# A change to a kernel

A Trainium2 kernel in Tile for eight cores. Each change is traced through the code before it is run; then its result is given, and at the end why.

## The inputs

From the reference program:

~~~python
kernel_name = 'mk_adj_preln_d2_adj_128_641b36'
def setup_float32(seed: int = 0):
    np.random.seed(seed)
    _w = jnp.asarray
    def _rec_inputs():
        import jax
        import jax.numpy as jnp
        _gk = jax.random.key(0)
        x = -0.003407 + 1.001 * jax.random.normal(jax.random.fold_in(_gk, 1), (3327, 128), jnp.float32)
        _a = jax.random.bernoulli(jax.random.fold_in(_gk, 2), 0.00961827, (3327, 3327))
        _a = jnp.logical_or(_a, jnp.swapaxes(_a, -1, -2))
        _a = jnp.logical_or(_a, jnp.eye(3327, dtype=bool))
        _af = _a.astype(jnp.float32)
        _af = _af * jax.random.uniform(jax.random.fold_in(_gk, 3), (3327, 3327), jnp.float32, 0.05, 1)
        adj = _af
        return x, adj
    x, adj = _rec_inputs()
    def _L0_gnn_setup():
        import jax, jax.numpy as jnp
        import numpy as np
        N = 1024
        IN_DIM = 128
        OUT_DIM = 128
        HEADS = 4
        def _gatv2_head(x, A_shape, w1, w2, a, Wlin):
            x1 = x @ w1
            x2 = x @ w2
            E = jax.nn.leaky_relu(x1[:, None, :] + x2[None, :, :], negative_slope=0.01)
            s = E @ a
            s = jnp.tanh(s / 8.0) * 8.0
            s = jnp.exp(s) * A_shape
            s = s / jnp.sum(s, axis=-1, keepdims=True)
            out = s @ x @ Wlin.T
            return jax.nn.leaky_relu(out, negative_slope=0.01)
        key = jax.random.key(0)
        ks = jax.random.split(key, 7)
        x = jax.random.normal(ks[0], (N, IN_DIM), dtype=jnp.float32)
        A_shape = jax.random.uniform(ks[1], (N, N), dtype=jnp.float32)
        w1 = jax.random.normal(ks[2], (HEADS, IN_DIM, OUT_DIM), dtype=jnp.float32)
        w2 = jax.random.normal(ks[3], (HEADS, IN_DIM, OUT_DIM), dtype=jnp.float32)
        a = jax.random.normal(ks[4], (HEADS, OUT_DIM), dtype=jnp.float32)
        Wlin = jax.random.normal(ks[5], (HEADS, OUT_DIM, IN_DIM), dtype=jnp.float32) * (1.0 / np.sqrt(IN_DIM))
        w = jax.random.normal(ks[6], (OUT_DIM * HEADS, OUT_DIM), dtype=jnp.float32)
        return {'x': x, 'A_shape': A_shape, 'w1': w1, 'w2': w2, 'a': a, 'Wlin': Wlin, 'w': w}
    _L0_gnn_all = _L0_gnn_setup()
    _L0_gnn_in = {k: v for k, v in _L0_gnn_all.items() if k in ('w1', 'w2', 'a', 'Wlin', 'w', )}
    del _L0_gnn_all
    def _L1_gnn_setup():
        import jax, jax.numpy as jnp
        import numpy as np
        N = 8192
        IN_DIM = 128
        OUT_DIM = 128
        EDGE_P = 0.002
        key = jax.random.key(0)
        k1, k2, k3, k4 = jax.random.split(key, 4)
        H = jax.random.normal(k1, (N, IN_DIM), dtype=jnp.float32)
        A = (jax.random.uniform(k2, (N, N)) < EDGE_P).astype(jnp.float32)
        limit = np.sqrt(6.0 / (IN_DIM + OUT_DIM)).astype(np.float32)
        W = jax.random.uniform(k3, (OUT_DIM, IN_DIM), minval=-limit, maxval=limit, dtype=jnp.float32)
        bound = 1.0 / np.sqrt(IN_DIM)
        b = jax.random.uniform(k4, (OUT_DIM,), minval=-bound, maxval=bound, dtype=jnp.float32)
        return {'H': H, 'A': A, 'W': W, 'b': b}
    _L1_gnn_all = _L1_gnn_setup()
    _L1_gnn_in = {k: v for k, v in _L1_gnn_all.items() if k in ('W', 'b', )}
    del _L1_gnn_all
    return {
        "x": x,
        "adj": adj,
        "L0_gnn_w1": _L0_gnn_in["w1"],
        "L0_gnn_w2": _L0_gnn_in["w2"],
        "L0_gnn_a": _L0_gnn_in["a"],
        "L0_gnn_Wlin": _L0_gnn_in["Wlin"],
        "L0_gnn_w": _L0_gnn_in["w"],
        "L1_gnn_W": _L1_gnn_in["W"],
        "L1_gnn_b": _L1_gnn_in["b"],
    }
def setup_inputs():
    return {k: jnp.asarray(v).astype(jnp.bfloat16) for k, v in setup_float32(0).items()}
~~~

## The kernel

This version passes the check below.

~~~python
import numpy as np
import ml_dtypes
import concourse.bass as bass
from concourse import mybir
dt = mybir.dt
OP = mybir.AluOpType
AF = mybir.ActivationFunctionType
E = mybir.EngineType
BF = dt.bfloat16
F32 = dt.float32
PSUM = bass.MemoryType.PSUM
N = 3327
D = 128
H = 4
C = 104
NB = 32
R = 416
RT = 4
NP = 13
EPS = 1e-5
ALPHA = 0.01
SEG = 13
NSEG = 8
CAP = 64
NF = 56
WX = H * D
HB = D + 2
ZE = 3 * D + 2
HW = RT * HB + RT * H
def input_shard_spec():
    return {}
def bc(ap, axis, n):
    ap = ap.unsqueeze(axis)
    shape = list(ap.shape)
    shape[axis] = n
    return ap.broadcast_to(shape)
def kernel(tc, ins, outs):
    nc = tc.nc
    x, adj = ins["x"], ins["adj"]
    out = outs[0]
    pid = nc.partition_id()
    start = nc.snap(pid * R - ((pid + 7) // 8), min_val=0, max_val=N - R)
    ident_d = nc.inline_tensor(np.eye(128).astype(ml_dtypes.bfloat16), name="ident_c")
    wt = np.zeros((C, 248), np.float32)
    for p in range(C):
        wt[p, 120 + p // SEG] = 2.0 ** (p % SEG)
    wt_d = nc.inline_tensor(wt.astype(ml_dtypes.bfloat16), name="wt_c")
    mkd = nc.dram_tensor("mkd", [2 * NP * NB, NSEG * 16], F32)
    x1d = nc.dram_tensor("x1d", [R, WX], BF)
    p1d = nc.dram_tensor("p1d", [R, NB * H], BF)
    lst = nc.dram_tensor("lst", [NP, 2, NB * 2 * CAP], BF)
    with tc.tile_pool(name="keep", bufs=1) as K:
        ident = K.tile([128, 128], BF, name="ident")
        AT = K.tile([C, RT, 8, R], BF, name="AT")
        HG = K.tile([128, 8, HW], BF, name="HG")
        hTo = K.tile([128, R], BF, name="hTo")
        xo = K.tile([C, RT, D], BF, name="xo")
        w1 = K.tile([128, H, D], BF, name="w1")
        w2 = K.tile([128, H, D], BF, name="w2")
        aT = K.tile([128, H], BF, name="aT")
        a2 = K.tile([128, H, 4, 4, 2, H], BF, name="a2")
        wlT = K.tile([128, H, D], BF, name="wlT")
        wo = K.tile([128, H, D], BF, name="wo")
        wgT = K.tile([128, D], BF, name="wgT")
        brow = K.tile([1, D], BF, name="brow")
        ones = K.tile([128, 128], BF, name="ones")
        onef = K.tile([128, 1], F32, name="onef")
        dinv = K.tile([C, RT], F32, name="dinv")
        nnz = K.tile([1, 1], F32, name="nnz")
        flag = K.tile([1, 1], dt.int32, name="flag")
        cnt = K.tile([128, 2 * 4], F32, name="cnt")
        prow = K.tile([128, 1], F32, name="prow")
        idk = K.tile([128, 128], F32, name="idk")
        numT = K.tile([128, H, R], BF, name="numT")
        identf = K.tile([128, 128], F32, name="identf")
        dinvB = K.tile([128, R], F32, name="dinvB")
        xn = K.tile([C, RT, D], F32, name="xn")
        zs = K.tile([128, RT * D + 2], BF, name="zs")
        za = K.tile([128, 8, ZE], BF, name="za")
        mh = K.tile([C, RT], F32, name="mh")
        Q = dict(ident=ident, ones=ones, xo=xo, wlT=wlT, wo=wo, wgT=wgT, brow=brow, dinv=dinv, numT=numT, xn=xn, zs=zs, mh=mh)
        with tc.tile_pool(name="xsp", bufs=1) as X, tc.tile_pool(name="lst", bufs=1) as Z:
            XS = [X.tile([128, RT, 8, WX], BF, name=f"xs{v}") for v in range(2)]
            OH0 = X.tile([128, NB, 2, CAP], BF, name="OH0")
            PL = [X.tile([128, 2, NB, H], BF, name=f"pl{v}") for v in range(2)]
            with tc.manual_schedule(engines={E.PE, E.Activation, E.DVE, E.Pool, E.SP}):
                ed = Edges(tc, Z, locals())
                with (tc.tile_pool(name="pro", bufs=1) as P,
                      tc.tile_pool(name="prop", bufs=2, space=PSUM) as PP):
                    prologue(tc, ins, start, P, PP, ed, locals())
                edge_scores(tc, ed, locals())
        fl = nc.values_load(flag[0:1, 0:1], min_val=0, max_val=1)
        with tc.If(fl != 0, label="dense"):
            dense_scores(tc, ident, AT, HG, hTo, w1, w2, aT, numT, Q)
            send_ahead(tc, za, zs)
        layer_tail(tc, out, ident, identf, AT, dinvB, xn, zs, za)
def zcol(t):
    return t * D + (ZE - 3 * D) * (t == RT - 1)
def row_tile(nc, P, psum, Q, t):
    i = slice(t * C, t * C + C)
    G = {}
    def tile(shape, d, name):
        return P.tile(shape, d, name="rt_" + name)
    def heads():
        G["po"] = psum([128, H, C], F32)
        for h in range(H):
            nc.tensor.matmul(G["po"][:, h, :], Q["wlT"][:, h, :], Q["numT"][:, h, i], start=True, stop=True)
    def leaky():
        zl = tile([128, H, C], F32, "zl")
        G["lh"] = tile([128, H, C], BF, "lh")
        nc.scalar.mul(zl[:], G["po"][:], ALPHA)
        nc.vector.tensor_tensor(G["lh"][:], G["po"][:], zl[:], OP.max)
    def concat():
        G["px"] = psum([C, D], F32)
        for h in range(H):
            nc.tensor.matmul(G["px"][:], G["lh"][:, h, :], Q["wo"][:, h, :], start=(h == 0), stop=(h == H - 1))
    def stats():
        xn = Q["xn"][:, t, :]
        st, mv = tile([C, 6], F32, "st"), tile([C, 2], F32, "mv")
        ve, rs, nm = [tile([C, 1], F32, n) for n in ("ve", "rs", "nm")]
        G.update(rs=rs, nm=nm)
        nc.vector.tensor_tensor(xn, G["px"][:], Q["xo"][:, t, :], OP.add)
        nc.vector.bn_stats(st[:], xn)
        nc.vector.bn_aggr(mv[:], st[:])
        nc.vector.tensor_scalar(ve[:], mv[:, 1:2], EPS, None, OP.add)
        nc.gpsimd.tensor_tensor(rs[:], ve[:], Q["mh"][:, 0:1], OP.pow)
        nc.vector.scalar_tensor_tensor(nm[:], mv[:, 0:1], -1.0, rs[:], OP.mult, OP.mult)
    def norm():
        G["h2"] = tile([C, D], BF, "h2")
        nc.scalar.activation(G["h2"][:], Q["xn"][:, t, :], AF.Relu, bias=G["nm"][:], scale=G["rs"][:])
    def turn():
        ps = psum([128, C], BF)
        G["h2T"] = tile([128, C], BF, "h2T")
        nc.tensor.transpose(ps[:], G["h2"][:], Q["ident"][0:C, 0:C])
        nc.vector.tensor_copy(G["h2T"][:], ps[:])
    def out():
        ph = psum([C, D], F32)
        nc.tensor.matmul(ph[:], G["h2T"][:], Q["wgT"][:], start=True, stop=False)
        nc.tensor.matmul(ph[:], Q["ones"][0:1, 0:C], Q["brow"][:], start=False, stop=True)
        nc.scalar.activation(Q["zs"][0:C, zcol(t):zcol(t) + D], ph[:], AF.Copy, scale=Q["dinv"][:, t:t + 1])
    return [(0.0, heads), (0.3, leaky), (2.2, concat), (2.4, stats), (4.6, norm), (6.2, turn), (7.6, out)]
def hrow(HG, b, n=D):
    t, r = b // 8, b % 8
    return HG[0:C, r, t * HB:t * HB + n]
def first(b):
    return (b % 8) * R + (b // 8) * C
def lin_in(nc, PL, p1d, ip):
    for w in range(2):
        a = ip * 32 + w * 16
        nc.sync.dma_start(out=PL[ip % 2][C:C + 16, w].rearrange("p b h -> p (b h)"), in_=p1d[a:a + 16, :])
def x_rows(nc, XS, x1d, ip, g):
    for w in range(2):
        a = ip * 32 + w * 16
        nc.sync.dma_start(out=XS[w][C:C + 16, g, :, :], in_=bc(x1d[a:a + 16, :], 1, 8))
def prologue(tc, ins, start, P, PP, ed, v):
    nc = tc.nc
    x, adj = ins["x"], ins["adj"]
    (ident, AT, HG, hTo, xo, w1, w2, aT, a2, wlT, wo, wgT, brow, ones, onef, dinv, nnz, prow, idk, XS, PL, cnt) = [
        v[k] for k in "ident AT HG hTo xo w1 w2 aT a2 wlT wo wgT brow ones onef dinv nnz prow idk XS PL cnt".split()]
    identf, dinvB, zs, mh = v["identf"], v["dinvB"], v["zs"], v["mh"]
    mkd, x1d, p1d, OH0 = v["mkd"], v["x1d"], v["p1d"], v["OH0"]
    An = P.tile([C, RT, NB * C], BF, name="An")
    idle = P.tile([128, 640], BF, name="idle")
    nc.vector.memset(idle[:], 0.0)
    nc.vector.memset(An[:, :, R:R + 1], 0.0)
    rows = adj[bass.ds(start, R), :].rearrange("(t p) c -> p t c", p=C)
    wt = P.tile([C, 248], BF, name="wt")
    an = P.tile([H, D], BF, name="an")
    wln = P.tile([128, H + 1, D], BF, name="wln")
    nc.sync.dma_start(out=xo[:], in_=x[bass.ds(start, R), :].rearrange("(t p) d -> p t d", p=C))
    nc.scalar.dma_start(out=ident[:], in_=v["ident_d"][:, :])
    nc.scalar.dma_start(out=an[:], in_=ins["L0_gnn_a"][:, :])
    nc.sync.dma_start(out=An[:, :, 0:R], in_=rows[:, :, 0:R])
    nc.scalar.dma_start(out=w2[:], in_=ins["L0_gnn_w2"][:, :, :].rearrange("h d f -> d h f"))
    nc.scalar.dma_start(out=wt[:], in_=v["wt_d"][:, :])
    nc.sync.dma_start(out=An[:, :, R + 1:2 * R], in_=rows[:, :, R:2 * R - 1])
    for q in range(1, 4):
        nc.sync.dma_start(out=An[:, :, 2 * R * q:2 * R * (q + 1)], in_=rows[:, :, 2 * R * q - 1:2 * R * (q + 1) - 1])
    nc.sync.dma_start(out=w1[:], in_=ins["L0_gnn_w1"][:, :, :].rearrange("h d f -> d h f"))
    nc.sync.dma_start(out=wln[:, 0:H, :], in_=ins["L0_gnn_Wlin"][:, :, :].rearrange("h o d -> o h d"))
    nc.sync.dma_start(out=wln[:, H, :], in_=ins["L1_gnn_W"][:, :])
    nc.sync.dma_start(out=wo[:], in_=ins["L0_gnn_w"][:, :].rearrange("(h o) f -> o h f", o=D))
    nc.sync.dma_start(out=brow[:], in_=ins["L1_gnn_b"][:].unsqueeze(0))
    pay = P.tile([128, RT, WX], BF, name="pay")
    pah = P.tile([128, HW], BF, name="pah")
    nc.gpsimd.memset(pah[:], 1.0)
    nc.gpsimd.memset(a2[:], 0.0)
    nc.gpsimd.memset(zs[96:, :], 0.0)
    nc.gpsimd.memset(zs[0:96, 3 * D:ZE], 0.0)
    nc.gpsimd.iota(prow[:], [[0, 1]], base=0, channel_multiplier=1, allow_small_or_imprecise_dtypes=True)
    nc.gpsimd.iota(idk[:], [[1, 128]], base=0, channel_multiplier=0, allow_small_or_imprecise_dtypes=True)
    nc.vector.memset(ones[:], 1.0)
    nc.vector.memset(onef[:], 1.0)
    nc.vector.memset(cnt[:], 0.0)
    nc.vector.memset(mh[:], -0.5)
    nc.vector.memset(pay[96:, :, :], 0.0)
    nc.vector.tensor_scalar(idk[:], idk[:], float(2 ** SEG), None, OP.mult)
    def spin(n):
        for k in range(n):
            pw = PP.tile([128, 512], F32, name="px2")
            nc.tensor.matmul(pw[:], idle[:, 0:128], idle[:, 128:], start=True, stop=True)
    spin(6)
    ps = PP.tile([128, H], BF, name="ptr", tag="pt", bufs=3)
    nc.tensor.transpose(ps[:], an[:], ident[0:H, 0:H])
    nc.scalar.copy(aT[:], ps[:])
    spin(2)
    wa = P.tile([128, 2, H], BF, name="wa")
    def linear(u, w):
        ps = PP.tile([128, H, D], BF, name="ptr", tag="pt", bufs=3)
        for h in range(H):
            nc.tensor.transpose(ps[:, h, :], w[:, h, :], ident[:])
        wT = P.tile([128, H, D], BF, name="wT", bufs=2)
        nc.scalar.copy(wT[:], ps[:])
        if u:
            spin(2)
        pa = PP.tile([128, H], F32, name="pq", bufs=1)
        for h in range(H):
            nc.tensor.matmul(pa[:, h:h + 1], wT[:, h, :], aT[:, h:h + 1], start=True, stop=True)
        nc.scalar.mul(wa[:, u, :], pa[:], ALPHA)
    linear(1, w2)
    spin(1)
    st = P.tile([C, RT, 6], F32, name="st")
    mv = P.tile([C, RT, 2], F32, name="mv")
    rs, ve, nm = [P.tile([C, RT], F32, name=n) for n in ("rs", "ve", "nm")]
    ho = P.tile([C, RT, D], BF, name="ho")
    for t in range(RT):
        nc.vector.bn_stats(st[:, t, :], xo[:, t, :])
    for t in range(RT):
        nc.vector.bn_aggr(mv[:, t, :], st[:, t, :])
    nc.vector.tensor_scalar(ve[:], mv[:, :, 1], EPS, None, OP.add)
    nc.gpsimd.tensor_tensor(rs[:], ve[:], mh[:], OP.pow)
    nc.vector.scalar_tensor_tensor(nm[:], mv[:, :, 0], -1.0, rs[:], OP.mult, OP.mult)
    for t in range(RT):
        nc.vector.tensor_scalar(ho[:, t, :], xo[:, t, :], rs[:, t:t + 1], nm[:, t:t + 1], OP.mult, OP.add)
    nc.vector.tensor_scalar(ho[:], ho[:], 0.0, None, OP.max)
    nc.gpsimd.tensor_copy(pah[0:C, 0:RT * HB].rearrange("p (t d) -> p t d", d=HB)[:, :, 0:D], ho[:])
    mks = P.tile([128, 2, R], F32, name="mks")
    nzc = P.tile([C, 16], F32, name="nzc")
    pm = {}
    mk_of = {}
    def cols(q):
        r, half = q // 2, q % 2
        ps = PP.tile([C, 2, R], BF, name="pat", tag="pt", bufs=3)
        for k in range(2):
            for t in range(RT):
                c = first(16 * half + 8 * k + r)
                nc.tensor.transpose(ps[:, k, t * C:(t + 1) * C], An[:, t, c:c + C], ident[0:C, 0:C])
        dst = AT[:, 2 * half:2 * half + 2, r, :]
        if q % 4 == 3:
            nc.vector.tensor_copy(dst, ps[:])
        else:
            nc.scalar.copy(dst, ps[:])
        mk = mk_of[q] = P.tile([C, 2, R], BF, name="mk", bufs=6)
        nc.vector.tensor_scalar(mk[:], dst, 0.0, 0.0, OP.not_equal, OP.add, accum_out=nzc[:, q:q + 1])
    def masks(q):
        r, half = q // 2, q % 2
        if r == 0:
            pm[half] = PP.tile([128, R], F32, name="pm")
        for k in range(2):
            b = 8 * k + r
            o = 120 - 8 * b
            nc.tensor.matmul(pm[half][:], wt[:, o:o + 128], mk_of[q][:, k, :], start=(r == 0 and k == 0), stop=(r == 7 and k == 1))
        if r == 7:
            nc.vector.tensor_copy(mks[:, half, :], pm[half][:])
            mask_out(half, 0, 8)
    def mask_out(half, g0, g1):
        dst = bass.AP(mkd[:, :].tensor, (g0 * NB + half * 16) * NSEG * 16, [[16, 128], [NB * NSEG * 16, g1 - g0], [1, 16]])
        nc.sync.dma_start(out=dst, in_=mks[:, half, 16 * g0:16 * g1].rearrange("p (g i) -> p g i", i=16))
    x1 = P.tile([C, RT, WX], BF, name="x1")
    p1 = P.tile([C, RT, NB, H], BF, name="p1")
    def rows_t():
        ps = PP.tile([128, R], BF, name="ptr", tag="pt", bufs=3)
        for t in range(RT):
            nc.tensor.transpose(ps[:, t * C:(t + 1) * C], ho[:, t, :], ident[0:C, 0:C])
        nc.scalar.copy(hTo[:], ps[:])
    def lin_rows(u):
        pq = PP.tile([C, RT, H], F32, name="pq", bufs=1)
        for t in range(RT):
            nc.tensor.matmul(pq[:, t, :], hTo[:, t * C:(t + 1) * C], wa[:, u, :], start=True, stop=True)
        if u:
            nc.vector.tensor_copy(pah[0:C, RT * HB:], pq[:].rearrange("p t h -> p (t h)"))
        else:
            for t in range(RT):
                nc.vector.tensor_copy(p1[:, t, :, :], bc(pq[:, t, :], 1, NB))
            nc.sync.dma_start(out=p1d[:, :].rearrange("(t p) f -> p t f", p=C), in_=p1[:].rearrange("p t b h -> p t (b h)"))
    def x2_rows(t):
        pw = PP.tile([C, 512], F32, name="px2")
        nc.tensor.matmul(pw[:], hTo[:, t * C:(t + 1) * C], w2[:].rearrange("d h f -> d (h f)"), start=True, stop=True)
        if t % 2:
            nc.vector.tensor_copy(pay[0:C, t, :], pw[:])
        else:
            nc.scalar.copy(pay[0:C, t, :], pw[:])
    def x1_rows(t):
        pw = PP.tile([C, 512], F32, name="px2")
        nc.tensor.matmul(pw[:], hTo[:, t * C:(t + 1) * C], w1[:].rearrange("d h f -> d (h f)"), start=True, stop=True)
        nc.scalar.copy(x1[:, t, :], pw[:])
        if t == RT - 1:
            nc.sync.dma_start(out=x1d[:, :].rearrange("(t p) f -> p t f", p=C), in_=x1[:])
    LAG = 4
    for q in range(16 + LAG):
        if q < 16:
            cols(q)
        if q >= LAG:
            masks(q - LAG)
        if q == 3:
            rows_t()
        if q == 4:
            lin_rows(1)
        if q in (4, 5, 6, 7):
            x2_rows(q - 4)
    mk0, mk1 = ed.load([0]), ed.load([1])
    hold = P.tile([1, 1], F32, name="hold")
    linear(0, w1)
    for t in range(RT):
        x1_rows(t)
    lin_rows(0)
    for half in range(2):
        mask_out(half, 8, 2 * NP)
    with tc.collective(replica_groups=[list(range(8))], shared_outs=[XS[0][:], HG[:]], sems=RT + 1) as cc:
        def send(k):
            if k < RT:
                cc.remote_dma_broadcast_einops(XS[0][:, k], pay[:, k, :], remote_sem=cc.sems[k], repeat="R p f -> S p R f")
            else:
                cc.remote_dma_broadcast_einops(HG[:], pah[:], remote_sem=cc.sems[k], repeat="R p f -> S p R f")
        send(0)
        send(RT)
        nc.gpsimd.tensor_copy(hold[:], mk0[0:1, 0, 0:1])
        for k in range(1, RT):
            send(k)
        cc.wait_inc(cc.sems[0], 16, acquire=[XS[0][:, 0]])
        cc.wait_inc(cc.sems[RT], 16, acquire=[HG[:]])
        for k in range(1, RT):
            cc.wait_inc(cc.sems[k], 16, acquire=[XS[0][:, k]])
    def group0(b0, b1):
        for lo, hi, k in ((0, C, 0), (C, 128, 1)):
            nc.sync.dma_start(out=OH0[lo:hi, b0:b1].rearrange("p b v s -> p (b v s)"),
                              in_=ed.lst[0, k, b0 * 2 * CAP:b1 * 2 * CAP].partition_broadcast(hi - lo))
    def x_copy(k):
        nc.sync.dma_start(out=XS[1][0:C, k, :, :], in_=XS[0][0:C, k, :, :])
        x_rows(nc, XS, x1d, 0, k)
    x_copy(0)
    lin_in(nc, PL, p1d, 0)
    x_copy(1)
    for h in range(H):
        for k in range(4):
            nc.gpsimd.tensor_copy(a2[:, h, k, k, :, h], aT[:, h:h + 1].broadcast_to([128, 2]))
    ops, more = ed.compact("a", [0], mk0), ed.compact("b", [1], mk1)
    for k in range(len(ops) - 1):
        ops[k][1]()
        if 8 <= k:
            more.pop(0)[1]()
    nc.vector.tensor_copy(identf[:], ident[:])
    group0(0, 8)
    group0(8, 16)
    x_copy(2)
    group0(16, 24)
    x_copy(3)
    group0(24, 32)
    pdr = PP.tile([1, R], F32, name="pq", bufs=1)
    for b in range(NB):
        nc.tensor.matmul(pdr[:], ones[0:C, 0:1], AT[:, b // 8, b % 8, :], start=(b == 0), stop=(b == NB - 1))
    dgr = P.tile([1, R], F32, name="dgr")
    nc.scalar.copy(dgr[:], pdr[:])
    ps = PP.tile([128, (H + 1) * D], BF, name="ptr", tag="pt", bufs=3)
    for k in range(H + 1):
        nc.tensor.transpose(ps[:, k * D:(k + 1) * D], wln[:, k, :], ident[:])
    nc.scalar.copy(wlT[:].rearrange("p h d -> p (h d)"), ps[:, 0:H * D])
    nc.scalar.copy(wgT[:], ps[:, H * D:])
    pdeg = PP.tile([C, RT], F32, name="pm")
    for t in range(RT):
        nc.tensor.matmul(pdeg[:, t:t + 1], dgr[:, t * C:(t + 1) * C], onef[0:1], start=True, stop=True)
    nz1 = P.tile([C, 1], F32, name="nz1")
    nc.vector.reduce_sum(nz1[:], nzc[:], axis=mybir.AxisListType.X)
    pnz = PP.tile([1, 1], F32, name="pm")
    nc.tensor.matmul(pnz[:], nz1[:], onef[0:C], start=True, stop=True)
    nc.vector.tensor_copy(nnz[:], pnz[:])
    for u in range(2):
        for w in range(2):
            nc.vector.tensor_copy(PL[u][0:C, w].rearrange("p (t r) h -> p t r h", r=8),
                                  HG[0:C, :, RT * HB:].rearrange("p r (t h) -> p t r h", h=H))
    dg, pos, dp = [P.tile([C, RT], F32, name=n) for n in ("dg", "pos", "dp")]
    nc.vector.tensor_scalar(dg[:], pdeg[:], 1.0, None, OP.add)
    nc.vector.tensor_scalar(pos[:], dg[:], 0.0, None, OP.is_gt)
    nc.vector.tensor_tensor(dg[:], dg[:], pos[:], OP.mult)
    nc.vector.tensor_scalar(dp[:], pos[:], -1.0, 1.0, OP.mult, OP.add)
    nc.vector.tensor_tensor(dg[:], dg[:], dp[:], OP.add)
    nc.gpsimd.tensor_tensor(dp[:], dg[:], mh[:], OP.pow)
    nc.vector.tensor_tensor(dinv[:], dp[:], pos[:], OP.mult)
    ops[-1][1]()
    for _, op in more:
        op()
    d4 = P.tile([C, RT, 128], F32, name="d4")
    for t in range(RT):
        nc.vector.tensor_copy(d4[:, t, :], dinv[:, t:t + 1].broadcast_to([C, 128]))
    pdb = PP.tile([128, R], F32, name="pm")
    for t in range(RT):
        nc.tensor.matmul(pdb[:, t * C:(t + 1) * C], d4[:, t, :], identf[0:C, 0:C], start=True, stop=True)
    nc.scalar.copy(dinvB[:], pdb[:])
    for k in range(9):
        pw = PP.tile([128, 512], F32, name="px2")
        nc.tensor.matmul(pw[:], ed.ls[:, 0].rearrange("p v s -> p (v s)"), idle[:, 128:], start=True, stop=True)
class Edges:
    def __init__(self, tc, P, v):
        self.nc, self.P = tc.nc, P
        self.mkd, self.lst, self.idk, self.cnt = [v[k] for k in "mkd lst idk cnt".split()]
    @staticmethod
    def room(tl):
        return 2 if tl == [1] else len(tl)
    def load(self, tl):
        nc = self.nc
        n = self.room(tl)
        mk = self.P.tile([128, n, 128], F32, name="cmk%d" % n, bufs=2 if n == 1 else 1)
        for u, t in enumerate(tl):
            n = min(2, NP - 2 * t) * 64
            if n < 128:
                nc.vector.memset(mk[n:, u, :], 0.0)
            for q in range(n // 64):
                nc.sync.dma_start(out=mk[q * 64:q * 64 + 64, u, :],
                                  in_=self.mkd[128 * t + 64 * q:128 * t + 64 * q + 64, :].rearrange("(w b) m -> b w m", w=2))
        return mk[:, 0:len(tl)]
    def compact(self, key, tl, mk):
        nc, P = self.nc, self.P
        n = len(tl)
        i32 = dt.int32
        ops = []
        def TT(*a):
            ops.append((1, lambda: nc.vector.tensor_tensor(*a)))
        def TS(*a, **k):
            ops.append((1, lambda: nc.vector.tensor_scalar(*a, **k)))
        def STT(*a):
            ops.append((1, lambda: nc.vector.scalar_tensor_tensor(*a)))
        def CP(*a):
            ops.append((1, lambda: nc.vector.tensor_copy(*a)))
        def MAX(*a):
            ops.append((3, lambda: nc.vector.max(*a)))
        def REP(*a):
            ops.append((3, lambda: nc.vector.match_replace(*a)))
        def T(s, shape, d=F32):
            m = self.room(tl)
            return P.tile([128, m] + shape, d, name=s + key + str(m))[:, 0:n]
        F, CF, K2, d16, mf, p2, rem = [T(s, [NF]) for s in "F CF K2 d16 mf p2 rem".split()]
        ki, eb = T("ki", [NF], i32), T("eb", [NF], i32)
        Y, X2, FC = T("Y", [6, 16]), T("X2", [16]), T("FC", [CAP])
        ky = T("ky", [128])
        STT(ky[:], mk[:], 0.0, bc(self.idk[:], 1, n), OP.is_gt, OP.mult)
        TT(ky[:], ky[:], mk[:], OP.add)
        for r in range(NF // 8):
            for u in range(n):
                MAX(F[:, u, 8 * r:8 * r + 8], ky[:, u, :])
            if r + 1 < NF // 8:
                for u in range(n):
                    REP(ky[:, u, :], F[:, u, 8 * r:8 * r + 8], ky[:, u, :], 0.0)
        def split(key, ki, mf, d16):
            CP(ki, key)
            TS(ki, ki, 2 ** SEG - 1, None, OP.bitwise_and)
            CP(mf, ki)
            TT(d16, key, mf, OP.subtract)
            TS(d16, d16, 16.0 / 2 ** SEG, -126.0, OP.mult, OP.add)
        def top(mf, d16, eb, p2, code):
            TS(p2.bitcast(i32), mf.bitcast(i32), 0x7F800000, None, OP.bitwise_and)
            TS(eb, mf.bitcast(i32), 23, None, OP.logical_shift_right)
            TT(code, d16, eb, OP.add)
            STT(code, mf, 0.0, code, OP.is_gt, OP.mult)
        split(F[:], ki[:], mf[:], d16[:])
        top(mf[:], d16[:], eb[:], p2[:], CF[:])
        TT(rem[:], mf[:], p2[:], OP.subtract)
        TT(K2[:], F[:], p2[:], OP.subtract)
        STT(K2[:], rem[:], 0.0, K2[:], OP.is_gt, OP.mult)
        for u in range(n):
            MAX(X2[:, u, 0:8], K2[:, u, :])
        for u in range(n):
            REP(K2[:, u, :], X2[:, u, 0:8], K2[:, u, :], 0.0)
        for u in range(n):
            MAX(X2[:, u, 8:16], K2[:, u, :])
        mx, dx = T("mx", [2, 16]), T("dx", [16])
        px, ex = T("px", [16]), T("ex", [2, 16], i32)
        kx = T("kx", [16], i32)
        split(X2[:], kx[:], mx[:, :, 0, :], dx[:])
        for lv in range(5):
            m = mx[:, :, lv % 2, :]
            TS(px[:].bitcast(i32), m.bitcast(i32), 0x7F800000, None, OP.bitwise_and)
            TS(ex[:, :, lv % 2, :], m.bitcast(i32), 23, None, OP.logical_shift_right)
            if lv < 4:
                TT(mx[:, :, (lv + 1) % 2, :], m, px[:], OP.subtract)
            TT(Y[:, :, 1 + lv, :], dx[:], ex[:, :, lv % 2, :], OP.add)
            STT(Y[:, :, 1 + lv, :], m, 0.0, Y[:, :, 1 + lv, :], OP.is_gt, OP.mult)
        CP(FC[:, :, 0:40], CF[:, :, 0:40])
        CP(Y[:, :, 0, :], CF[:, :, 40:56])
        for r in range(3):
            for u in range(n):
                MAX(FC[:, u, 40 + 8 * r:48 + 8 * r], Y[:, u].rearrange("p a b -> p (a b)"))
            if r < 2:
                for u in range(n):
                    yv = Y[:, u].rearrange("p a b -> p (a b)")
                    REP(yv, FC[:, u, 40 + 8 * r:48 + 8 * r], yv, 0.0)
        ci, lo, sg = [T(s, [CAP], i32) for s in "ci lo sg".split()]
        ls, vd = T("ls", [2, CAP], BF), T("vd", [CAP], BF)
        self.ls = ls
        TS(ci[:], FC[:], 1.0, None, OP.subtract)
        TS(lo[:], ci[:], 15, None, OP.bitwise_and)
        TS(sg[:], ci[:], 8, None, OP.logical_shift_right)
        TS(ci[:], ci[:], 4, 15, OP.logical_shift_right, OP.bitwise_and)
        STT(ls[:, :, 0, :], sg[:], float(SEG), lo[:], OP.mult, OP.add)
        TS(ls[:, :, 1, :], ci[:], float(C), None, OP.add)
        def store():
            for u, t in enumerate(tl):
                for q in range(min(2, NP - 2 * t)):
                    nc.sync.dma_start(out=self.lst[2 * t + q].rearrange("v (p s) -> p v s", s=CAP),
                                      in_=ls[q * 64:q * 64 + 64, u, :, :])
        ops.append((1, store))
        for u, t in enumerate(tl):
            ops.append((1, lambda u=u, t=t: nc.vector.tensor_scalar(vd[:, u, :], FC[:, u, :], 0.5, 0.0, OP.is_gt, OP.add,
                                                                    accum_out=self.cnt[:, t:t + 1])))
        return ops
DVE_RELU = (7, 15)
def edge_scores(tc, ed, v):
    nc = tc.nc
    (AT, HG, a2, XS, PL, x1d, p1d, ident, prow, cnt, onef, nnz, flag, numT) = [
        v[k] for k in "AT HG a2 XS PL x1d p1d ident prow cnt onef nnz flag numT".split()]
    with (tc.tile_pool(name="em", bufs=1, reuse_waits="tile") as P,
          tc.tile_pool(name="ez", bufs=2, space=PSUM) as PZ,
          tc.tile_pool(name="eo", bufs=1, space=PSUM) as PO):
        ev = []
        def at(t, fn):
            ev.append((t, len(ev), fn))
        G = [dict() for _ in range(NP)]
        U = 16
        OHS = [v["OH0"], P.tile([128, NB, 2, CAP], BF, name="OH1")]
        OJS = [P.tile([128, NB, 128], BF, name=f"OJ{k}") for k in range(2)]
        def flat(ip):
            return OHS[ip % 2][:].rearrange("p b v s -> p (b v s)")
        def lists(ip):
            nc.sync.dma_start(out=flat(ip)[0:C], in_=ed.lst[ip, 0].partition_broadcast(C))
            nc.sync.dma_start(out=flat(ip)[C:], in_=ed.lst[ip, 1].partition_broadcast(128 - C))
        def onehot(ip):
            nc.vector.tensor_scalar(flat(ip), flat(ip), prow[:], None, OP.is_equal)
        def turned(ip):
            nc.sync.dma_start_transpose(out=OJS[ip % 2][:], in_=flat(ip))
        def rowis(ip):
            OI = G[ip]["OI"] = P.tile([128, 16, NB], BF, name="OI", bufs=2)
            nc.gpsimd.tensor_copy(OI[:], OJS[ip % 2][:, :, C:C + 16].rearrange("e b i -> e i b"))
        def linrows(ip):
            lin_in(nc, PL, p1d, ip)
        def xrows(ip, g):
            x_rows(nc, XS, x1d, ip, g)
        def z(ip, u):
            g, h = u // H, u % H
            OH = OHS[ip % 2]
            pz = G[ip]["z", u] = PZ.tile([128, 8, 2, CAP], F32, name="pz")
            for k in range(8):
                for w in range(2):
                    nc.tensor.matmul(pz[:, k, w, :], XS[w][0:C + 16, g, k, h * D:(h + 1) * D], OH[0:C + 16, 8 * g + k, w, :],
                                     start=True, stop=True)
        def relu(ip, u):
            Rt = G[ip]["R", u] = P.tile([128, 8, 128], BF, name="Rt", bufs=5)
            src = G[ip]["z", u][:].rearrange("p k v s -> p k (v s)")
            if u in DVE_RELU and ip > 1 and (ip, u) != (NP - 1, U - 1):
                nc.vector.tensor_scalar(Rt[:], src, 1.0 - ALPHA, 0.0, OP.mult, OP.max)
            else:
                nc.scalar.activation(Rt[:], src, AF.Relu, scale=1.0 - ALPHA)
        def lin(ip, g):
            if g == 0:
                G[ip]["psc"] = PO.tile([128, NB, 2, H], F32, name="psc")
            for k in range(8):
                b = 8 * g + k
                nc.tensor.matmul(G[ip]["psc"][:, b, :, :], OHS[ip % 2][0:C + 16, b].rearrange("p v s -> p (v s)"),
                                 PL[ip % 2][0:C + 16, :, b, :], start=(b == 0), stop=False)
        def score(ip, u):
            g, h = u // H, u % H
            for k in range(8):
                b = 8 * g + k
                nc.tensor.matmul(G[ip]["psc"][:, b - b % 4:b - b % 4 + 4, :, :], G[ip]["R", u][:, k, :], a2[:, h, b % 4, :, :, :],
                                 start=False, stop=(b == NB - 1 and h == H - 1))
        def weights(ip):
            th = P.tile([128, H, NB], F32, name="th", bufs=2)
            se = G[ip]["se"] = P.tile([128, H, NB], BF, name="se", bufs=2)
            for w in range(2):
                e = slice(64 * w, 64 * w + 64)
                nc.scalar.activation(th[e], G[ip]["psc"][e, :, w, :].rearrange("e b h -> e h b"), AF.Tanh, scale=0.125)
            nc.scalar.activation(se[:], th[:], AF.Exp, scale=8.0)
        def spread(ip, b0=0, b1=NB):
            if b0 == 0:
                G[ip]["T"] = P.tile([128, H, 16, NB], BF, name="T", bufs=2)
            nc.vector.tensor_tensor(G[ip]["T"][:, :, :, b0:b1], bc(G[ip]["OI"][:, :, b0:b1], 1, H),
                                    bc(G[ip]["se"][:, :, b0:b1], 2, 16), OP.mult)
        def scat(ip, g, wide=False):
            Tf = G[ip]["T"][:].rearrange("e h i b -> e (h i) b")
            if wide:
                pz = PZ.tile([128, 2, 8, H * 16], F32, name="pz")
                ps = [pz[:, w] for w in range(2)]
            else:
                ps = [PO.tile([128, 8, H * 16], F32, name=f"ps{w}") for w in range(2)]
            G[ip]["pst", g] = ps
            for k in range(8):
                for w in range(2):
                    e = slice(64 * w, 64 * w + 64)
                    nc.tensor.matmul(ps[w][:, k, :], OJS[ip % 2][e, 8 * g + k, :], Tf[e, :, 8 * g + k], start=True, stop=True)
        def adjm(ip, g, w):
            if w == 0:
                G[ip]["ST", g] = P.tile([C, 8, 2, H, 16], BF, name="ST", bufs=3)
            a = ip * 32 + w * 16
            nc.vector.tensor_tensor(G[ip]["ST", g][:, :, w], G[ip]["pst", g][w][0:C].rearrange("j k (h i) -> j k h i", h=H),
                                    bc(AT[:, g, :, a:a + 16], 2, H), OP.mult)
        def num(ip, g, k0):
            if g == 0 and k0 == 0:
                G[ip]["pn"] = PO.tile([128, D + 1], F32, name="pn")
            for k in range(k0, k0 + 4):
                b = 8 * g + k
                nc.tensor.matmul(G[ip]["pn"][:], G[ip]["ST", g][:, k].rearrange("j v h i -> j (v h i)"), hrow(HG, b, D + 1),
                                 start=(b == 0), stop=(b == NB - 1))
        def quot(ip):
            pn = G[ip]["pn"]
            rc = P.tile([128, 1], F32, name="rc", bufs=2)
            nN = G[ip]["nN"] = P.tile([128, D], BF, name="nN", bufs=2)
            nc.vector.reciprocal(rc[:], pn[:, D:D + 1])
            nc.vector.tensor_scalar(nN[:], pn[:, 0:D], rc[:], None, OP.mult)
        def turn(ip):
            ps = PO.tile([128, 2, H, 16], BF, name="psc" if ip == NP - 2 else "ps0")
            nc.tensor.transpose(ps[:].rearrange("p v h i -> p (v h i)"), G[ip]["nN"][:], ident[:])
            for w in range(2):
                a = ip * 32 + w * 16
                nc.vector.tensor_copy(numT[:, :, a:a + 16], ps[:, w])
        for ip in range(NP):
            o = U * ip
            for u in range(U):
                at(o + u, lambda ip=ip, u=u: z(ip, u))
                at(o + u + 0.5, lambda ip=ip, u=u: relu(ip, u))
                at(o + u + (2.6 if u else 3.4), lambda ip=ip, u=u: score(ip, u))
            for g in range(4):
                at(o + 4 * g + (2.2 if g else 3.2), lambda ip=ip, g=g: lin(ip, g))
            if ip + 1 < NP:
                at(o + 3.7, lambda ip=ip: lists(ip + 1))
                at(o + 3.8, lambda ip=ip: linrows(ip + 1))
                at(o + 9.5, lambda ip=ip: onehot(ip + 1))
                for g in range(4):
                    at(o + 4 * g + 4.3, lambda ip=ip, g=g: xrows(ip + 1, g))
            at(o + 4.6, lambda ip=ip: turned(ip))
            at(o + 10.2, lambda ip=ip: rowis(ip))
            n = o + U
            if ip == NP - 1:
                at(n + 2.7, lambda ip=ip: weights(ip))
                for k in range(2):
                    at(n + 2.8 + 0.05 * k, lambda ip=ip, b=16 * k: spread(ip, b, b + 16))
                for g, t in enumerate((n + 2.9, n + 2.95, n + 3.7, n + 4.5)):
                    at(t, lambda ip=ip, g=g: scat(ip, g, g in (1, 2)))
                    for w in range(2):
                        at(t + 0.2, lambda ip=ip, g=g, w=w: adjm(ip, g, w))
                        at(t + 3.0 + w, lambda ip=ip, g=g, w=w: num(ip, g, 4 * w))
                at(n + 9.0, lambda ip=ip: quot(ip))
                at(n + 10.0, lambda ip=ip: turn(ip))
                continue
            dt_ = 3.1 if ip == NP - 2 else 4.0
            at(n + 1.9, lambda ip=ip: weights(ip))
            at(n + 3.5, lambda ip=ip: spread(ip))
            for g in range(4):
                t = n + 5.1 + dt_ * g
                at(t, lambda ip=ip, g=g: scat(ip, g))
                for w in range(2):
                    at(t + 0.2, lambda ip=ip, g=g, w=w: adjm(ip, g, w))
                    at(t + 2.3 + w, lambda ip=ip, g=g, w=w: num(ip, g, 4 * w))
            at(n + 8.6 + 3.1 * dt_ + (2.0 if ip == NP - 2 else 0.0), lambda ip=ip: quot(ip))
            at(n + 9.8 + 3.1 * dt_ + (2.0 if ip == NP - 2 else 0.0), lambda ip=ip: turn(ip))
        for t in range(RT):
            t0 = U * (3 * t + 4) + 22.4
            for dt_, fn in row_tile(nc, P, lambda shape, d: PO.tile(shape, d, name="ps1"), v["Q"], t):
                at(t0 + dt_, fn)
        def pieces(key, tl, t0, t1):
            q, due = [], [0, 0]
            def start():
                q.extend(ed.compact(key, tl, ed.load(tl)))
                due[1] = sum(w for w, _ in q)
            def step(f):
                while q and due[0] <= f * due[1]:
                    w, op = q.pop(0)
                    due[0] += w
                    op()
            at(t0, start)
            for k in range(150):
                at(t0 + 3 + (t1 - t0 - 3) * k / 150, lambda k=k: step(k / 150))
            at(t1, lambda: step(2))
        pieces("b", [2, 3], 0.5, 50.0)
        pieces("b", [4, 5], 51.0, 112.0)
        pieces("a", [6], 113.0, 150.0)
        def check():
            vs = P.tile([128, 1], F32, name="vs")
            nc.vector.reduce_sum(vs[:], cnt[:], axis=mybir.AxisListType.X)
            pf = PO.tile([1, 1], F32, name="ps0")
            nc.tensor.matmul(pf[:], vs[:], onef[:], start=True, stop=True)
            fd = P.tile([1, 1], F32, name="fd")
            nc.vector.tensor_tensor(fd[:], nnz[:], pf[:], OP.not_equal)
            nc.vector.tensor_copy(v["zs"][0:1, 3 * D:3 * D + 1], fd[:])
        def ahead():
            za = v["za"]
            send_ahead(tc, za, v["zs"])
            fa = P.tile([1, 1], F32, name="fa")
            nc.vector.reduce_max(fa[:], za[0:1, :, 3 * D], axis=mybir.AxisListType.X)
            nc.vector.tensor_copy(flag[:], fa[:])
        at(U * 11 + 15.5, ahead)
        at(160.0, check)
        at(U * NP - 2.0, lambda: tc.mark_branch_hint_location("dense", "LikelyTaken", engines=[E.PE]))
        at(U * NP + 23.0, lambda: tc.mark_branch_hint_location("dense", "LikelyTaken", engines=[E.DVE]))
        def begin():
            for b in range(0, NB, 8):
                oh = OHS[0][:, b:b + 8].rearrange("p b v s -> p (b v s)")
                nc.vector.tensor_scalar(oh, oh, prow[:], None, OP.is_equal)
        at(-1.0, begin)
        for _, _, fn in sorted(ev, key=lambda e: e[:2]):
            fn()
def send_ahead(tc, za, zs):
    with tc.collective(replica_groups=[list(range(8))], shared_outs=[za[:]], sems=1) as cc:
        (recv,) = cc.sems
        cc.remote_dma_broadcast_einops(za[:], zs[:, 0:ZE], remote_sem=recv, repeat="R p f -> S p R f")
        cc.wait_inc(recv, 16, acquire=[za[:]])
def dense_scores(tc, ident, AT, HG, hTo, w1, w2, aT, numT, Q):
    nc = tc.nc
    ATf = AT[:].rearrange("p t r i -> p (t r) i")
    with tc.tile_pool(name="fb", bufs=1) as P, tc.tile_pool(name="fbp", bufs=2, space=PSUM) as PP:
        x2T = P.tile([128, H, RT, 8, C], BF, name="x2T")
        x1T = P.tile([128, H, R], F32, name="x1T")
        hT = P.tile([128, RT, 8, C], BF, name="hT")
        zero = P.tile([C, 128], BF, name="zerof")
        nc.vector.memset(zero[:], 0.0)
        with tc.For_i(0, 8, 1) as r:
            for t in range(RT):
                pt = PP.tile([128, C], BF, name="pft")
                hs = P.tile([C, D], BF, name="hsf")
                nc.vector.tensor_copy(hs[:], HG[0:C, bass.ds(r, 1), t * HB:t * HB + D].rearrange("p a d -> p (a d)"))
                nc.tensor.transpose(pt[:], hs[:], ident[0:C, 0:C])
                nc.vector.tensor_copy(hT[:, t, bass.ds(r, 1), :].rearrange("p a c -> p (a c)"), pt[:])
        for h in range(H):
            ps = PP.tile([128, 512], F32, name="pfx")
            nc.tensor.matmul(ps[:, 0:R], w1[:, h, :], hTo[:], start=True, stop=True)
            nc.vector.tensor_copy(x1T[:, h, :], ps[:, 0:R])
            with tc.For_i(0, 8, 1) as r:
                ps = PP.tile([128, RT, C], F32, name="pfx")
                hs = P.tile([128, RT, C], BF, name="hsx")
                nc.vector.tensor_copy(hs[:], hT[:, :, bass.ds(r, 1), :].rearrange("p t a c -> p t (a c)"))
                nc.tensor.matmul(ps[:], w2[:, h, :], hs[:], start=True, stop=True)
                nc.vector.tensor_copy(x2T[:, h, :, bass.ds(r, 1), :].rearrange("p t a c -> p t (a c)"), ps[:])
        with tc.For_i(0, NP, 1) as ip:
            ST = P.tile([C, NB, 128], BF, name="STf")
            with tc.For_i(0, 32, 1) as r:
                th = P.tile([C, H, NB], F32, name="thf")
                for h in range(H):
                    b1 = P.tile([128, 1], F32, name="b1f")
                    nc.vector.tensor_copy(b1[:], x1T[:, h, bass.ds(ip * 32 + r, 1)])
                    z = P.tile([128, NB * C], BF, name="zf", bufs=2)
                    nc.scalar.activation(z[:], x2T[:, h].rearrange("p t r c -> p (t r c)"), AF.Identity, bias=b1[:])
                    nc.vector.scalar_tensor_tensor(z[:], z[:], ALPHA, z[:], OP.mult, OP.max)
                    with tc.For_i(0, 8, 1) as q:
                        sc = PP.tile([C, 4], F32, name="pfs")
                        zq = P.tile([128, 4 * C], BF, name="zqf")
                        nc.vector.tensor_copy(zq[:], z[:, bass.ds(q * (4 * C), 4 * C)])
                        for b in range(4):
                            nc.tensor.matmul(sc[:, b:b + 1], zq[:, b * C:(b + 1) * C], aT[:, h:h + 1], start=True, stop=True)
                        nc.scalar.activation(th[:, h, bass.ds(q * 4, 4)], sc[:], AF.Tanh, scale=0.125)
                nc.scalar.activation(th[:], th[:], AF.Exp, scale=8.0)
                col = nc.snap((r // 16) * 64 + r % 16)
                for h in range(H):
                    nc.vector.tensor_tensor(ST[:, :, bass.ds(col + 16 * h, 1)],
                                            th[:, h, :].unsqueeze(2), ATf[:, :, bass.ds(ip * 32 + r, 1)], OP.mult)
            acc = P.tile([128, D + 1], F32, name="accf")
            nc.vector.memset(acc[:], 0.0)
            with tc.For_i(0, 8, 1) as r:
                pn = PP.tile([128, D + 1], F32, name="pfx")
                hs = P.tile([C, HW], BF, name="hsn")
                nc.vector.tensor_copy(hs[:], HG[0:C, bass.ds(r, 1), :].rearrange("p a d -> p (a d)"))
                for t in range(RT):
                    ss = P.tile([C, 128], BF, name="ssf")
                    nc.vector.tensor_copy(ss[:], ST[:, bass.ds(r + 8 * t, 1), :].rearrange("p a d -> p (a d)"))
                    nc.tensor.matmul(pn[:], ss[:], hs[:, t * HB:t * HB + D + 1], start=(t == 0), stop=(t == RT - 1))
                nc.vector.tensor_tensor(acc[:], acc[:], pn[:], OP.add)
            rc = P.tile([128, 1], F32, name="rcf")
            nc.vector.reciprocal(rc[:], acc[:, D:D + 1])
            nN = P.tile([128, D], BF, name="nNf")
            nc.vector.tensor_scalar(nN[:], acc[:, 0:D], rc[:], None, OP.mult)
            pt = PP.tile([128, 2, H, 16], BF, name="pft")
            nc.tensor.transpose(pt[:].rearrange("p v h i -> p (v h i)"), nN[:], ident[:])
            for w in range(2):
                for h in range(H):
                    nc.vector.tensor_copy(numT[:, h, bass.ds(ip * 32 + w * 16, 16)], pt[:, w, h, :])
        for t in range(RT):
            for _, fn in row_tile(nc, P, lambda shape, d: PP.tile(shape, d, name="pft"), Q, t):
                fn()
def layer_tail(tc, out, ident, identf, AT, dinvB, xn, zs, za):
    nc = tc.nc
    with tc.tile_pool(name="tail", bufs=1) as P, tc.tile_pool(name="tailp", bufs=1, space=PSUM) as PP:
        zl = P.tile([128, 8, D], BF, name="zl")
        yo = P.tile([128, RT * D], BF, name="yo")
        ya = P.tile([128, 8, RT * D], BF, name="ya")
        nc.gpsimd.memset(yo[96:, :], 0.0)
        py = PP.tile([128, R], F32, name="py")
        px = PP.tile([128, R], F32, name="px")
        with tc.collective(replica_groups=[list(range(8))], shared_outs=[zl[:]], sems=1) as cc:
            (recv,) = cc.sems
            cc.remote_dma_broadcast_einops(zl[:], zs[:, ZE:], remote_sem=recv, repeat="R p f -> S p R f")
            cc.wait_inc(recv, 16, acquire=[zl[:]])
        for b in range(24):
            nc.tensor.matmul(py[:], za[0:C, b % 8, (b // 8) * D:(b // 8 + 1) * D], AT[:, b // 8, b % 8, :], start=(b == 0), stop=False)
        for t in range(RT):
            nc.tensor.matmul(py[:, t * C:(t + 1) * C], zs[0:C, zcol(t):zcol(t) + D], ident[0:C, 0:C], start=False, stop=False)
        for t in range(RT):
            nc.tensor.transpose(px[:, t * C:(t + 1) * C], xn[:, t, :], identf[0:C, 0:C])
        for b in range(24, NB):
            nc.tensor.matmul(py[:], zl[0:C, b % 8, :], AT[:, b // 8, b % 8, :], start=False, stop=(b == NB - 1))
        y = P.tile([128, R], F32, name="y")
        yT = P.tile([128, R], BF, name="yT")
        nc.vector.tensor_tensor(y[:], py[:], dinvB[:], OP.mult)
        nc.vector.scalar_tensor_tensor(yT[:], y[:], 0.0, px[:], OP.max, OP.add)
        yv = yT[:].rearrange("d (p t) -> d t p", t=RT)
        po = PP.tile([C, RT, D], BF, name="po")
        for t in range(RT):
            nc.tensor.transpose(po[:, t, :], yv[:, t, :], ident[:])
        nc.vector.tensor_copy(yo[0:C, 0:2 * D], po[:, 0:2, :].rearrange("p t d -> p (t d)"))
        nc.scalar.copy(yo[0:C, 2 * D:], po[:, 2:4, :].rearrange("p t d -> p (t d)"))
        with tc.collective(replica_groups=[list(range(8))], shared_outs=[ya[:]], sems=1) as cc:
            (recv,) = cc.sems
            cc.remote_dma_broadcast_einops(ya[:], yo[:], remote_sem=recv, repeat="R p f -> S p R f")
            cc.wait_inc(recv, 16, acquire=[ya[:]])
        nc.sync.dma_start(out=out[R - 1:N, :].rearrange("(r p t) d -> p r (t d)", p=C, t=RT), in_=ya[0:C, 1:, :])
        nc.scalar.dma_start(out=out[0:R - RT, :].rearrange("(p t) d -> p (t d)", t=RT), in_=ya[0:C - 1, 0, :])
        nc.scalar.dma_start(out=out[R - RT:R - 1, :].rearrange("(p t) d -> p (t d)", p=1), in_=ya[C - 1:C, 0, 0:(RT - 1) * D])
~~~

## The check

Each version is built for the chip and then run in the instruction-level simulator with its race detector on. The run must end, and the outputs must be finite and agree with the reference within bounds. A version can fail by a data race, a semaphore race, a deadlock, NaN or inf, wrong values, a read of memory that it has not written, or a refusal by the build. The simulator fills memory that was never written with NaN and refuses most reads of bytes that still belong to an earlier tile. Tile gives a tile its slot at its first write; tiles of one tag take their slots in the order in which the code first writes them, while other ready work may be reordered; a deadlock over slots is found when the kernel is built.

## Change 1, to the kernel above

~~~diff
--- before.py
+++ after.py
@@ -324,7 +324,7 @@
                 cc.remote_dma_broadcast_einops(HG[:], pah[:], remote_sem=cc.sems[k], repeat="R p f -> S p R f")
         send(0)
         send(RT)
-        nc.gpsimd.tensor_copy(hold[:], mk0[0:1, 0, 0:1])
+        nc.gpsimd.tensor_copy(hold[:], mk1[64:65, 0, 0:1])
         for k in range(1, RT):
             send(k)
         cc.wait_inc(cc.sems[0], 16, acquire=[XS[0][:, 0]])
@@ -344,18 +344,9 @@
     for h in range(H):
         for k in range(4):
             nc.gpsimd.tensor_copy(a2[:, h, k, k, :, h], aT[:, h:h + 1].broadcast_to([128, 2]))
-    ops, more = ed.compact("a", [0], mk0), ed.compact("b", [1], mk1)
-    for k in range(len(ops) - 1):
-        ops[k][1]()
-        if 8 <= k:
-            more.pop(0)[1]()
-    nc.vector.tensor_copy(identf[:], ident[:])
-    group0(0, 8)
-    group0(8, 16)
-    x_copy(2)
-    group0(16, 24)
-    x_copy(3)
-    group0(24, 32)
+    ops = ed.compact("a", [0], mk0)
+    ls0 = ed.ls
+    more = ed.compact("b", [1], mk1)
     pdr = PP.tile([1, R], F32, name="pq", bufs=1)
     for b in range(NB):
         nc.tensor.matmul(pdr[:], ones[0:C, 0:1], AT[:, b // 8, b % 8, :], start=(b == 0), stop=(b == NB - 1))
@@ -370,35 +361,53 @@
     for t in range(RT):
         nc.tensor.matmul(pdeg[:, t:t + 1], dgr[:, t * C:(t + 1) * C], onef[0:1], start=True, stop=True)
     nz1 = P.tile([C, 1], F32, name="nz1")
-    nc.vector.reduce_sum(nz1[:], nzc[:], axis=mybir.AxisListType.X)
-    pnz = PP.tile([1, 1], F32, name="pm")
-    nc.tensor.matmul(pnz[:], nz1[:], onef[0:C], start=True, stop=True)
-    nc.vector.tensor_copy(nnz[:], pnz[:])
-    for u in range(2):
-        for w in range(2):
-            nc.vector.tensor_copy(PL[u][0:C, w].rearrange("p (t r) h -> p t r h", r=8),
-                                  HG[0:C, :, RT * HB:].rearrange("p r (t h) -> p t r h", h=H))
     dg, pos, dp = [P.tile([C, RT], F32, name=n) for n in ("dg", "pos", "dp")]
-    nc.vector.tensor_scalar(dg[:], pdeg[:], 1.0, None, OP.add)
-    nc.vector.tensor_scalar(pos[:], dg[:], 0.0, None, OP.is_gt)
-    nc.vector.tensor_tensor(dg[:], dg[:], pos[:], OP.mult)
-    nc.vector.tensor_scalar(dp[:], pos[:], -1.0, 1.0, OP.mult, OP.add)
-    nc.vector.tensor_tensor(dg[:], dg[:], dp[:], OP.add)
-    nc.gpsimd.tensor_tensor(dp[:], dg[:], mh[:], OP.pow)
-    nc.vector.tensor_tensor(dinv[:], dp[:], pos[:], OP.mult)
+    d4 = P.tile([C, RT, 128], F32, name="d4")
+    T = {}
+    def count():
+        T["pnz"] = PP.tile([1, 1], F32, name="pm")
+        nc.tensor.matmul(T["pnz"][:], nz1[:], onef[0:C], start=True, stop=True)
+    def lin_cols(u, w):
+        nc.vector.tensor_copy(PL[u][0:C, w].rearrange("p (t r) h -> p t r h", r=8),
+                              HG[0:C, :, RT * HB:].rearrange("p r (t h) -> p t r h", h=H))
+    def wide():
+        pdb = PP.tile([128, R], F32, name="pm")
+        for t in range(RT):
+            nc.tensor.matmul(pdb[:, t * C:(t + 1) * C], d4[:, t, :], identf[0:C, 0:C], start=True, stop=True)
+        nc.scalar.copy(dinvB[:], pdb[:])
+    side = [lambda: nc.vector.reduce_sum(nz1[:], nzc[:], axis=mybir.AxisListType.X), count,
+            lambda: nc.vector.tensor_scalar(dg[:], pdeg[:], 1.0, None, OP.add),
+            lambda: nc.vector.tensor_scalar(pos[:], dg[:], 0.0, None, OP.is_gt),
+            lambda: nc.vector.tensor_tensor(dg[:], dg[:], pos[:], OP.mult),
+            lambda: nc.vector.tensor_scalar(dp[:], pos[:], -1.0, 1.0, OP.mult, OP.add),
+            lambda: nc.vector.tensor_tensor(dg[:], dg[:], dp[:], OP.add),
+            lambda: nc.gpsimd.tensor_tensor(dp[:], dg[:], mh[:], OP.pow),
+            lambda: nc.vector.tensor_copy(nnz[:], T["pnz"][:]),
+            lambda: nc.vector.tensor_copy(identf[:], ident[:])]
+    side += [lambda u=u, w=w: lin_cols(u, w) for u in range(2) for w in range(2)]
+    side += [lambda: nc.vector.tensor_tensor(dinv[:], dp[:], pos[:], OP.mult)]
+    side += [lambda t=t: nc.vector.tensor_copy(d4[:, t, :], dinv[:, t:t + 1].broadcast_to([C, 128])) for t in range(RT)]
+    side += [wide]
+    for k in range(len(ops) - 1):
+        ops[k][1]()
+        if k < 40 and k % 2 == 1:
+            more.pop(0)[1]()
+        elif k >= 40 and k % 2 == 1 and side:
+            side.pop(0)()
+    for fn in side:
+        fn()
+    group0(0, 8)
+    group0(8, 16)
+    x_copy(2)
+    group0(16, 24)
+    x_copy(3)
+    group0(24, 32)
+    for k in range(9):
+        pw = PP.tile([128, 512], F32, name="px2")
+        nc.tensor.matmul(pw[:], ls0[:, 0].rearrange("p v s -> p (v s)"), idle[:, 128:], start=True, stop=True)
     ops[-1][1]()
     for _, op in more:
         op()
-    d4 = P.tile([C, RT, 128], F32, name="d4")
-    for t in range(RT):
-        nc.vector.tensor_copy(d4[:, t, :], dinv[:, t:t + 1].broadcast_to([C, 128]))
-    pdb = PP.tile([128, R], F32, name="pm")
-    for t in range(RT):
-        nc.tensor.matmul(pdb[:, t * C:(t + 1) * C], d4[:, t, :], identf[0:C, 0:C], start=True, stop=True)
-    nc.scalar.copy(dinvB[:], pdb[:])
-    for k in range(9):
-        pw = PP.tile([128, 512], F32, name="px2")
-        nc.tensor.matmul(pw[:], ed.ls[:, 0].rearrange("p v s -> p (v s)"), idle[:, 128:], start=True, stop=True)
 class Edges:
     def __init__(self, tc, P, v):
         self.nc, self.P = tc.nc, P
~~~

### Trace

1. The diff, hunk by hunk.
- Hunk 1: the Pool `tensor_copy` into `hold` reads `mk1[64:65, 0, 0:1]` instead of `mk0[0:1, 0, 0:1]`.
- Hunk 2: `ls0 = ed.ls` is saved between two `compact` calls. The op loop, `identf` copy, `group0` calls and `x_copy(2)`, `x_copy(3)` leave this place.
- Hunk 3: degree, count, `PL` and `d4` work becomes closures in `side`, drained inside the op loop. Tag "pm" tiles `pnz` and `pdb` are now created inside closures. `group0`/`x_copy` follow the loop. Nine "px2" matmuls read `ls0`, and the rest of `more` comes last.

2. Is `mk1[64]` written before the Pool reads it? `load([1])` has `room` 2, so the tile is `[128, 2, 128]` under "cmk2", returned as `mk[:, 0:1]`. With t=1, `n = min(2, 13 - 2) * 64 = 128`, so q runs 0 and 1, and q=1 writes `mk[64:128, 0, :]` from `mkd` rows 192..255. Those rows are g=6,7. `mask_out(half, 0, 8)` for both halves wrote g=0..7 and is traced before `ed.load([1])`. Partition 64 therefore has its writer.

3. Is the operand legal on Pool? The input is one fp32 element at partition 64, a quadrant start; the output is one at partition 0. Both are in SBUF and there is a single input. The Trainium skill's GPSIMD page says core k owns 16 partitions in ordinary compute, but gives no rule that the input and output start partitions must agree. The quadrant hang rule concerns VectorE instructions with two SBUF inputs. Some doubt remains over a builder check, but no printed line refuses it.

4. Can the new wait close a cycle? Pool now waits on the SP load of `mk1`. That load needs `mask_out`, which needs the DVE copies of `pm[half]`, PE masks and the transposes of `An`. The Pool work these depend on (such as the `rs` pow, which precedes `ho`) is earlier in Pool order than `send(0)`. SP issues the loads before anything that depends on the sends: `x_copy(0)` is later on SP. No edge returns to `hold`. It delays `send(1..3)` and the Pool work behind them.

5. Does dropping the `mk0` read remove an ordering? `hold`'s value is never read. `mk0` is still read by the first DVE `STT` of `compact`, whose RAW wait on both load DMAs Tile makes. The "cmk2" slot is next written by `load([2, 3])`, behind the `mk1` readers, `hold` now among them.

6. The op count, with n=1: key building 2, rounds 7+6=13 (15), `split` 5 (20), `top` 4 (24), then 3 (27), MAX/REP/MAX 3 (30), `split` 5 (35), five levels 5·4+4=24 (59), CP 2 (61), 3+2 (66), six list ops (72), `store` (73), `vd` (74). The loop runs k=0..72, so index 72 is `store` and index 73 is the `vd` count, called later as `ops[-1][1]()`.

7. The interleaving. k=1,3,…,39 pops 20 entries of `more`, in order. k=41,43,…,71 pops 16 entries of `side`. `side` holds 10+4+1+4+1=20; entries 0..15 go inside the loop and the last four (`d4` for t=1,2,3, then `wide`) go in `for fn in side`. The 54 remaining `more` ops run at the end. Tags for "a" end in "a1" and for "b" in "b2", so the two lists share no scratch.

8. Is any `side` entry ahead of its producer? `nz1` is entry 0 and `count` entry 1, and `nnz` (8) reads `T["pnz"]` after 1 created and wrote it. `dg` 2, `pos` 3, `dg` 4, `dp` 5, `dg` 6, pow 7 on Pool, `dinv` at 14: same order as before. `identf` is 9 and `wide` 19. `d4` entries 15..18 follow `dinv`. The lambdas bind `t=t`, `u=u`, `w=w`; `wide` loops its own t. The only reads of `identf`, `dinvB` and `nnz` outside come after the prologue.

9. Does "pm", with its two slots, still turn? First writes run `pm[0]`, `pm[1]`, `pdeg`, `pnz`, `pdb`. `pdeg` needs `pm[0]` drained by the `mks` copy, done in the earlier loop; `pnz` needs `pm[1]`. `pdb` needs `pdeg` freed, whose only reader is entry 2 on DVE, ahead of `wide`. DVE waits on PE at entry 2 for `pdeg`, and PE reaches it through `pdr`, the Activation copy to `dgr` and transposes that need no entry of `side`. At entry 8 DVE needs `pnz`, which needs only entry 0. No cycle forms. `pnz` is written in another bank from the `pdeg` that DVE reads, which is what the PSUM collision rule asks.

10. Pool in this stretch: pow at entry 7 sits behind the collective waits and the `a2` copies, as in the old text. DVE reaches `dinv` at k=69 and blocks for it; none of those waits needs DVE work from after k=69. `x1d` and the `pay` rows were produced earlier. `lin_cols` reads `HG`, acquired by `cc.wait_inc(cc.sems[RT], 16, acquire=[HG[:]])`, traced above.

11. Is `ls0` the right bytes, fully written? `self.ls = ls` executes while `compact("a", …)` builds, so `ls0` is the AP of "lsa1", `[128, 1, 2, 64]`. Ops 70 and 71 write `[.., 0, :]` and `[.., 1, :]`, both before the nine matmuls in the trace. `ls0[:, 0]` flattens to 128 bf16 columns, a valid stationary operand, against a zero `idle`. Empty entries (`FC` = 0) give ci=-1 and large but finite values, so no NaN arises. The next "lsa1" tile comes with `pieces("a", [6])`, and Tile orders it behind these reads.

12. `group0` and OH0: every `group0` call follows `store` at k=72, and Tile keeps the RAW on `lst`. `begin` reads OH0 after all four calls. `x_copy(2)`, `x_copy(3)` precede the relevant `z` calls. The second list's store lands before `lists(2)`, still later in the trace. `cnt[:, 0:1]` and `cnt[:, 1:2]` get their `vd` ops once each.

13. Space: no new SBUF tile is made; `d4` is only created earlier in the text under the same pool, and the PP tags remain 2+3+1+2=8 banks.

14. Weighing: every moved read retains its producer ahead of it, and the slot rotation stands. The riskiest new access is the Pool read at partition 64 into partition 0, its bytes supplied by the q=1 `dma_start` into `mk[q * 64:q * 64 + 64, u, :]`. Forecast: it should pass, with slight doubt over that operand at build.

Verdict before the run: it passes the check (chance of passing: 90 in 100).

### Result

The version passed the check.

## Why change 1 passed

A near version read memory that it had not written, or went out of bounds:

~~~text
concourse.bass_interp.WorkerFailure: Worker process crashed during simulation: 1 (exit code 1), 2 (exit code 1), 3 (exit code 1), 4 (exit code 1), 5 (exit code 1), 6 (exit code 1), 7 (exit code 1), 8 (exit code 1)
Worker 1 raised RuntimeError: Attempt to read data for sbuf tensor lsb2_680 (id: 122) accessed memory that's uninitialized
(The other workers' errors are in this exception's `raised`, and on stderr.)
~~~

From that version to this one:

~~~diff
--- before.py
+++ after.py
@@ -345,5 +345,7 @@
         for k in range(4):
             nc.gpsimd.tensor_copy(a2[:, h, k, k, :, h], aT[:, h:h + 1].broadcast_to([128, 2]))
-    ops, more = ed.compact("a", [0], mk0), ed.compact("b", [1], mk1)
+    ops = ed.compact("a", [0], mk0)
+    ls0 = ed.ls
+    more = ed.compact("b", [1], mk1)
     pdr = PP.tile([1, R], F32, name="pq", bufs=1)
     for b in range(NB):
@@ -403,5 +405,5 @@
     for k in range(9):
         pw = PP.tile([128, 512], F32, name="px2")
-        nc.tensor.matmul(pw[:], ed.ls[:, 0].rearrange("p v s -> p (v s)"), idle[:, 128:], start=True, stop=True)
+        nc.tensor.matmul(pw[:], ls0[:, 0].rearrange("p v s -> p (v s)"), idle[:, 128:], start=True, stop=True)
     ops[-1][1]()
     for _, op in more:
~~~

The weak place is the block of nine "px2" matmuls. The change puts them ahead of `for _, op in more:`, so any list they read must already be complete at that point.

`compact` runs `self.ls = ls` while it builds its op list, not when the ops run. After both calls `ed.ls` therefore names the second list's tile, "lsb2". Only 20 ops of `more` run inside the loop (odd k below 40). The two that write `ls` have indices 70 and 71 of 74, so they run after the matmuls.

The near version read `ed.ls[:, 0]` there, and its message names exactly that tile: `sbuf tensor lsb2_680 ... accessed memory that's uninitialized`.

In this version `ls0 = ed.ls` stands between the two `compact` calls and names "lsa1". The loop runs k = 0 to 72 of the first list, so ops 70 and 71 fill both halves of that tile before the first matmul.

In the kernel before the change `ed.ls` named "lsb2" too. It was safe there because all of `more` ran before the matmuls.

The rule comes from the code and the message: a Python attribute names the tile of the last call, and the simulator refuses a matmul's read of unwritten bytes.

On a chip. No chip run of this version is shown, and a pass in the simulator leaves that open.

The trace in hindsight. The forecast was right. Step 11 decided it: `ls0` is bound while "lsa1" is the latest tile, and ops 70 and 71 write it before the matmuls. Steps 6 and 7 supply counts that hold on recount: 74 ops, 20 of `more` and 16 of `side` inside the loop.

Step 10 is false in "sits behind the collective waits" as far as that means the `cc.wait_inc` calls: these, on `cc.sems` and without `block_collective=True`, execute nothing and do not hold Pool here. On Pool the pow at entry 7 follows only the earlier Pool instructions, and it also waits for the `dg` that entry 6 writes on DVE; reads of `HG` and `XS[0]` carry the collective's waits.

Step 3's doubt about the Pool copy from partition 64 to partition 0 is settled as far as build and simulator go. No step rested on a left-out line.

To carry over. When a read through an attribute that each builder call overwrites is moved ahead of deferred ops, check which call set the attribute last and whether that call's writing ops have already run.
